# A change to a kernel

A Trainium2 kernel in raw Bass. Each change is traced through the code before it is run; then its result is given, and at the end why.

## The inputs

From the reference program:

~~~python
kernel_name = 'mk_conv_seq_d2_conv_nchw64_4b49e2'
~~~

The reference program's inputs, by name, type and shape:

~~~text
x: float32 [8, 64, 128, 128]
L0_conv_Wq: float32 [64, 64]
L0_conv_bq: float32 [64]
L0_conv_Wk: float32 [64, 64]
L0_conv_bk: float32 [64]
L0_conv_dw0: float32 [64, 1, 5, 1]
L0_conv_bdw0: float32 [64]
L0_conv_pw0: float32 [64, 64]
L0_conv_bpw0: float32 [64]
L0_conv_g0: float32 [64]
L0_conv_be0: float32 [64]
L0_conv_dw1: float32 [64, 1, 1, 5]
L0_conv_bdw1: float32 [64]
L0_conv_pw1: float32 [64, 64]
L0_conv_bpw1: float32 [64]
L0_conv_g1: float32 [64]
L0_conv_be1: float32 [64]
L0_conv_Wh: float32 [64, 128]
L0_conv_bh: float32 [64]
L0_conv_Wo: float32 [64, 64]
L0_conv_bo: float32 [64]
L0_conv_Wp: float32 [64, 64]
L0_conv_bp: float32 [64]
L0_conv_gn: float32 [64]
L0_conv_bn_: float32 [64]
L1_conv_in_proj_w: float32 [256, 64]
L1_conv_conv_w: float32 [128, 4]
L1_conv_conv_b: float32 [128]
L1_conv_x_proj_w: float32 [36, 128]
L1_conv_dt_proj_w: float32 [128, 4]
L1_conv_dt_proj_b: float32 [128]
L1_conv_A_log: float32 [128, 16]
L1_conv_D: float32 [128]
L1_conv_out_proj_w: float32 [64, 128]
L1_conv_proj_w: float32 [64, 64]
L1_conv_proj_b: float32 [64]
L1_conv_ln_g: float32 [64]
L1_conv_ln_b: float32 [64]
~~~

## The kernel

This version passes the check below. Parts that the changes do not touch are left out, as marked.

~~~python
import math
from contextlib import ExitStack
import numpy as np
import concourse.bass as bass
from concourse import mybir
F32 = mybir.dt.float32
BF16 = mybir.dt.bfloat16
ALU = mybir.AluOpType
ACT = mybir.ActivationFunctionType
AX = mybir.AxisListType
LN_EXP = "natural_log_exp_and_others"
P = 128
B, C, H, W = 8, 64, 128, 128
HP, WP = H // 2, W // 2
N = HP * WP
TB = 512
NQ = N // TB
KT = N // P
S1_BETWEEN = (1, 2, 4, 5)
S1_EARLY = 12
S1_FIRST = 8
ROW_T = 30
RSTD_T = 16
PADH = HP + 4
D = 128
S = 16
TAPS = 4
EPS = 1e-5
INV_STD = float(1.0 / np.sqrt(1.0 + 1e-5))
TILES = B * H * W // TB
TPI = TILES // B
PAIRS = TPI // 2
HEAD = 64
TAIL = 576
LAYOUT = [
# ... lines 36 to 50 left out
NCOL = _o
def operand(tile, name):
    o, r, c = AT[name]
    return tile[0:r, o:o + c]
def attention_phase(nc, x, small, rows, zn):
    with ExitStack() as ctx:
        def sb(name, shape, dt=F32):
            return ctx.enter_context(nc.sbuf_tensor(name, shape, dt))
        def psum(name):
            return ctx.enter_context(nc.psum_tensor(name, [P, TB], F32))
        def sem(name):
            return ctx.enter_context(nc.semaphore(name))
# ... lines 63 to 160 left out
        def queries(p, ch, lo=0, hi=P):
            return qlast[p][lo:hi, :] if ch == NQ - 1 else qf[lo:hi, ch * TB:ch * TB + TB]
# ... lines 163 to 172 left out
            def load_x(b):
                with sp.Fori(0, 4) as c2:
                    for s in range(2):
                        sp.wait_ge(pooled[s], (b * 4 + c2) * 2)
                        for h in range(2):
                            sp.dma_start(xin[s][64 * h:64 * h + 64, :, :].rearrange("p h w -> p (h w)"),
                                         x[b, :, bass.ds((c2 * 2 + s) * 2048, 2048)]).then_inc(x_in[s], 16)
            def store_zn(b, chunks):
                for j in chunks:
                    s = j % 2
                    sp.wait_ge(zn_ready[s], b * (NQ // 2) + j // 2 + 1)
                    dst = zn[bass.ds(HEAD + b * N + j * TB, TB), :]
                    sp.dma_start(dst.rearrange("(q p) c -> p q c", p=P),
                                 znb[s][:, :, :]).then_inc(zn_out[s], 16)
# ... lines 187 to 198 left out
        def _(pool):
# ... lines 200 to 217 left out
            def horizontal(b):
# ... lines 219 to 223 left out
                for ch in range(NQ):
# ... lines 225 to 227 left out
                    for k in range(5):
# ... lines 229 to 232 left out
                        pool.tensor_tensor(to, xh[:, ch * 8:ch * 8 + 8, k:k + WP], tap, ALU.mult)\
                            .then_inc(tap_h if k == 0 else tap_x, 1)
                        if k > 0:
                            pool.wait_ge(tap_x, (b * NQ + ch) * 4 + k)
                            pool.tensor_tensor(yh, yh, to, ALU.add).then_inc(tap_h, 1)
            def rests(b, p):
                for ch in range(NQ):
                    cols = slice(ch * TB, ch * TB + TB)
                    pool.wait_ge(qh_done, b * NQ + ch + 1)
                    pool.wait_ge(ka_done, b * NQ + ch)
                    pool.wait_ge(tap_h, (b + 1) * 5 * NQ)
                    pool.sem_inc(pool_passed, 1)
                    pool.tensor_tensor(qm[:, cols], queries(p, ch), qh[:, cols], ALU.subtract).then_inc(qm_done, 1)
                    pool.wait_ge(kh_done, b * NQ + ch + 1)
                    pool.wait_ge(qm_done, b * NQ + ch + 1)
                    pool.tensor_tensor(ka[p][64:128, cols], kt[p][64:128, cols], ka[p][64:128, cols],
                                       ALU.subtract).then_inc(ka_done, 1)
# ... lines 250 to 262 left out
        def _(dve):
            dve.wait_ge(small_in, 32)
            dve.tensor_scalar(dwq[:, :], w("dw"), 0.25, None, ALU.mult).then_inc(setup_v, 1)
            dve.tensor_scalar(woq[:, 0:C], w("woT"), 0.25, None, ALU.mult).then_inc(setup_v, 1)
            for i in range(2):
                dve.tensor_scalar(sbr[:, i:i + 1], w(f"g{i}"), INV_STD, None, ALU.mult).then_inc(setup_v, 1)
            dve.wait_ge(setup_v, 4)
            for i in range(2):
                dve.tensor_scalar(pws[:, i, :], w(f"pw{i}"), sbr[:, i:i + 1], None, ALU.mult).then_inc(setup_v, 1)
            for i in range(2):
                dve.scalar_tensor_tensor(tbr[:, i, 0:1], w(f"bpw{i}"), sbr[:, i:i + 1], w(f"be{i}"),
                                         ALU.mult, ALU.add).then_inc(setup_v, 1)
            dve.wait_ge(setup_p, 2)
            dve.tensor_scalar(wc[:, :], st[0][:, 0:P], C ** -0.5, None, ALU.mult).then_inc(setup_v, 1)
            dve.tensor_scalar(bqq[:, 0:1], st[1][:, 0:1], w("bh"), C ** -0.5, ALU.add, ALU.mult).then_inc(setup_v, 1)
            dve.tensor_copy(bov[:, 0:C], w("bo")).then_inc(setup_v, 1)
            dve.wait_ge(setup_p, 3)
            dve.tensor_copy(gq[:, :], s1[0][0:64, 0:C - 1]).then_inc(setup_v, 1)
            dve.wait_ge(setup_p, 5)
            dve.tensor_scalar(woq[:, C:2 * C - 1], s1[1][0:64, 0:C - 1], 0.25, None, ALU.mult).then_inc(setup_v, 1)
            dve.tensor_copy(bov[:, C:2 * C - 1], mb[:, 0:C - 1]).then_inc(setup_v, 1)
            def tap(b, ch, k):
                yv = yc[0:64, bass.ds(ch * TB, TB)].rearrange("p (h w) -> p h w", w=WP)
                rows_k = xv[:, bass.ds(ch * 8 + k, 8), :]
                if k == 0:
                    dve.wait_ge(ph_mm, b * NQ)
                    dve.tensor_scalar(yv, rows_k, dwq[0:64, 0:1], None, ALU.mult).then_inc(tap_v, 1)
                else:
                    dve.wait_ge(tap_v, (b * NQ + ch) * 5 + k)
                    dve.scalar_tensor_tensor(yv, rows_k, dwq[0:64, k:k + 1], yv, ALU.mult,
                                             ALU.add).then_inc(tap_v, 1)
            def maximum(g, t):
                kc, qb = t // 4, t % 4
                dve.wait_ge(s1_mm, g * 32 + t + 1)
                dve.tensor_reduce(mpart[:, qb * 8 + kc:qb * 8 + kc + 1], s1[t % 2][:, :], AX.X,
                                  ALU.max).then_inc(s1_max, 1)
                if t == 31:
                    dve.wait_ge(s1_max, g * 32 + 32)
                    dve.wait_ge(mrow_mm, g)
                    dve.tensor_reduce(mq[:, :], mpart[:, :].rearrange("p (q k) -> p q k", k=8), AX.X,
                                      ALU.max).then_inc(mq_done, 1)
            def shift_row(g, par):
                dve.wait_ge(mh_done, g + 1)
                for lo in (32, 96):
                    dve.scalar_tensor_tensor(mneg[par][lo:lo + 32, :], s1[0][lo:lo + 32, :], -1.0,
                                             mneg[par][lo:lo + 32, :], ALU.mult,
                                             ALU.subtract).then_inc(mneg_done, 1)
            def quotients(b, p, j):
                g = b * NQ + j
                dve.wait_ge(zt_mm, g + 1)
                dve.reciprocal(rden[:, :], zt[:, :, C]).then_inc(z_step, 1)
                dve.wait_ge(z_step, g * 9 + 1)
                for qb in range(4):
                    vq = vv[p][:, j * 4 + qb, 0:C]
                    dve.scalar_tensor_tensor(z[:, qb, :], zt[:, qb, 0:C], rden[:, qb:qb + 1], vq,
                                             ALU.mult, ALU.add).then_inc(z_step, 1)
            def moments(g):
                for qb in range(4):
                    dve.wait_ge(z_step, g * 9 + 2 + qb)
                    dve.bn_stats(stats[:, qb, :], z[:, qb, :]).then_inc(z_step, 1)
            def variances(g):
                dve.wait_ge(z_step, g * 9 + 9)
                dve.sem_inc(dve_passed, 1)
                for qb in range(4):
                    dve.bn_aggr(mv[:, qb, :], stats[:, qb, :]).then_inc(var_done, 1)
            def centred(g):
                dve.wait_ge(rstd_done, g + 1)
                dve.wait_ge(var_done, g * 4 + 4)
                for qb in range(4):
                    dve.tensor_scalar(zn1[:, qb, :], z[:, qb, :], mv[:, qb, 0:1], rstd[:, qb:qb + 1],
                                      ALU.subtract, ALU.mult).then_inc(ln_step, 1)
            def normalised(b, j):
                j2, s = j // 2, j % 2
                g = b * NQ + j
                dve.wait_ge(ln_step, g * 5 + 4)
                dve.tensor_tensor(zn2[:, :, :], zn1[:, :, :], w("gn").unsqueeze(1).broadcast_to([P, 4, C]),
                                  ALU.mult).then_inc(ln_step, 1)
                dve.wait_ge(ln_step, g * 5 + 5)
                dve.wait_ge(zn_out[s], (b * (NQ // 2) + j2) * 16)
                dve.tensor_tensor(znb[s][:, :, :], zn2[:, :, :], w("bn").unsqueeze(1).broadcast_to([P, 4, C]),
                                  ALU.add).then_inc(zn_ready[s], 1)
            def mean(b):
                for s in range(2):
                    dve.wait_ge(pooled[s], (b + 1) * 8)
                dve.wait_ge(tg_ready, b * 2 * NQ)
                dve.tensor_reduce(gsum[0:64, :], xv[:, 2:2 + HP, :], AX.XY, ALU.add).then_inc(gap_v, 1)
                dve.wait_ge(gap_v, b * 3 + 1)
                for half in range(2):
                    dve.tensor_scalar(gapf[64 * half:64 * half + 64, :], gsum[0:64, :], 1.0 / (16 * N), None,
                                      ALU.mult).then_inc(gap_v, 1)
            def keys_values(b, p, behind):
                def bias_values(ch):
                    dve.wait_ge(v_mm, b * NQ + ch + 1)
                    dve.tensor_tensor(vv[p][:, ch * 4:ch * 4 + 4, 0:2 * C - 1],
                                      mb[:, 0:4 * (2 * C - 1)].rearrange("p (t c) -> p t c", c=2 * C - 1),
                                      bov[:, :].unsqueeze(1).broadcast_to([P, 4, 2 * C - 1]), ALU.add)\
                       .then_inc(v_done, 1)
# ... lines 360 to 371 left out
                for ch in range(NQ):
# ... lines 373 to 377 left out
                    dve.scalar_tensor_tensor(kb[:, :], st[2 * (ch % 2) + 1][:, :], w("bk"), sg[ch % 2][:, :],
                                             ALU.add, ALU.mult).then_inc(kb_done, 1)
                    dve.wait_ge(kb_done, g + 1)
                    dve.tensor_tensor(kt[p][:, cols], kb[:, :], kt[p][:, cols], ALU.add).then_inc(kf_done, 1)
# ... lines 382 to 420 left out
            def image(b, p, first, more):
                for j in range(NQ):
                    chunk(b, p, j, first, more)
# ... lines 424 to 442 left out
        def _(act):
            def shift(g, par):
                act.wait_ge(mrow_mm, g + 1)
                act.mul(mneg[par][:, :], s1[0][:, :], -1.0).then_inc(mh_done, 1)
            def outputs(g):
                act.wait_ge(pv_mm, (g + 1) * (KT // 2))
                act.wait_ge(zt_mm, g)
                act.copy(osb[:, :], ob[:, :]).then_inc(o_done, 1)
            def rstds(g):
                act.wait_ge(var_done, g * 4 + 4)
                act.activation(lnv[:, :], mv[:, :, 1], ACT.Ln, bias=w("eps")).then_inc(setup_a, 1)
                act.wait_ge(setup_a, g + 1)
                act.activation(rstd[:, :], lnv[:, :], ACT.Exp, scale=-0.5).then_inc(rstd_done, 1)
            def scaled(p, ch, half):
                cols, rows_c, tops = slice(ch * TB, ch * TB + TB), slice(ch * 8, ch * 8 + 8), slice(ch * 8 + 2, ch * 8 + 10)
                lo = 64 * half
                src = xv[:, tops, :] if half == 0 else xh[:, rows_c, 2:2 + WP]
                act.activation(kt[p][lo:lo + 64, cols].rearrange("p (h w) -> p h w", w=WP), src, ACT.Copy,
                               scale=gapf[lo:lo + 64, :]).then_inc(tg_ready, 1)
            def round_keys(b, p, ch):
                act.wait_ge(kf_done, b * NQ + ch + 1)
                act.copy(ka[p][:, ch * TB:ch * TB + TB], kt[p][:, ch * TB:ch * TB + TB]).then_inc(kh_done, 1)
            def keys_queries(b, p):
# ... lines 466 to 471 left out
                for ch in range(NQ):
                    g = b * NQ + ch
                    act.wait_ge(qk_mm, g * 2 + 1)
                    act.wait_ge(kb_done, g - 1) if ch > 0 else act.wait_ge(kb_done, g)
                    act.activation(sg[ch % 2][:, :], st[2 * (ch % 2)][:, :], ACT.Sigmoid, bias=w("bq"))\
                       .then_inc(sig_done, 1)
# ... lines 478 to 513 left out
            def image(b, p, first, more):
                for j in range(NQ):
                    chunk(b, p, j, first, more)
# ... lines 517 to 532 left out
        def _(pe):
# ... lines 534 to 546 left out
            def score_block(g, p, j, t):
                pe.wait_ge(s1_max, g * 32 + t - 1) if t >= 2 else pe.wait_ge(s1_max, g * 32)
                kc, qb = t // 4, t % 4
                q = slice(j * TB + qb * P, j * TB + qb * P + P)
                keys = ka[p][:, kc * TB:kc * TB + TB]
                pe.matmul(s1[t % 2][:, :], qh[:, q], keys, start=True, stop=False)
                pe.matmul(s1[t % 2][:, :], qm[:, q], keys, start=False, stop=True).then_inc(s1_mm, 1)
            def rounded(b, t):
                if t % 4 == 0:
                    if t == 0:
                        pe.wait_ge(qm_done, b * NQ + 1)
                    pe.wait_ge(ka_done, b * NQ + t // 4 + 1)
                    pe.sem_inc(pe_passed, 1)
            def max_rows(g):
                pe.wait_ge(mq_done, g + 1)
                for qb in range(4):
                    mm = pe.matmul(s1[0][:, qb * P:qb * P + P], mq[:, qb:qb + 1].broadcast_to([P, P]), w("ident"),
                                   start=True, stop=True)
                mm.then_inc(mrow_mm, 1)
            def weighted(g, p, k):
                if k == 0:
                    pe.wait_ge(o_done, g)
                pe.wait_ge(exp_done, g * KT + k + 2)
                for half in range(2):
                    mm = pe.matmul(ob[64 * half:64 * half + 64, :], vv[p][:, k + half, C:2 * C],
                                   prob[(k + half) % 8][:, :], start=(k == 0), stop=(k == KT - 2))
                mm.then_inc(pv_mm, 1)
            def project(g):
                pe.wait_ge(o_done, g + 1)
                for qb in range(4):
                    mm = pe.matmul(zt[:, qb, :], osb[:, qb * P:qb * P + P], w("wpX"), start=True, stop=True)
                mm.then_inc(zt_mm, 1)
            def keys_queries(b, p, behind, pq):
                def gates(ch):
                    g = b * NQ + ch
                    cols = slice(ch * TB, ch * TB + TB)
                    pe.wait_ge(tg_ready, g * 2 + 2)
                    pe.wait_ge(kb_done, g - 1 if ch > 0 else g)
                    if ch == 0 and behind is not None:
                        pe.wait_ge(exp_done, behind * KT)
                    pe.sem_inc(pe_passed, 1)
                    for half in range(2):
                        lo = 64 * half
                        pe.matmul(st[2 * (ch % 2) + half][:, :], w("wqk")[lo:lo + 64, :], kt[p][lo:lo + 64, cols],
                                  start=True, stop=True).then_inc(qk_mm, 1)
                def own_values(ch):
                    pe.wait_ge(v_done, b * NQ + ch)
                    if ch == 0 and behind is not None:
                        pe.wait_ge(z_step, (behind - 1) * 9)
                    pe.sem_inc(pe_passed, 1)
                    for t in range(4):
                        o = 2 * WP + (ch * 4 + t) * P
                        mm = pe.matmul(mb[:, t * (2 * C - 1):(t + 1) * (2 * C - 1)], xb[0:64, o:o + P], woq[:, :],
                                       start=True, stop=True)
                    mm.then_inc(v_mm, 1)
                def own_queries(ch):
                    g = b * NQ + ch
                    pe.wait_ge(gelu_done, g + 1)
                    if ch == 0:
                        if behind is not None:
                            pe.wait_ge(o_done, behind)
                    else:
                        pe.wait_ge(qf_done, g)
                    pe.matmul(ob[:, :], wc[:, :], yc[:, ch * TB:ch * TB + TB], start=True,
                              stop=True).then_inc(ph_mm, 1)
# ... lines 612 to 641 left out
            def chunk(b, p, j, first, more):
# ... lines 643 to 646 left out
                fresh = more and j == NQ - 1
                pb, pp = (b, p) if j > 0 else (b - 1, 1 - p)
                blocks, total = 0, S1_EARLY if deferred else 32 if more or j < NQ - 1 else 0
                def ahead(blocks):
                    if fresh:
                        rounded(b + 1, blocks)
                    score_block(g + 1, 1 - p if fresh else p, 0 if fresh else j + 1, blocks)
                pe.wait_ge(mneg_done, g * 2 + 2)
                if fresh:
# ... lines 656 to 660 left out
                def scores(i):
                    banks = [st[(2 * i + half) % 4] for half in range(2)]
                    for half in range(2):
                        lo = 64 * half
                        pe.matmul(banks[half][:, :], erow[lo:lo + 64, :], mneg[par][lo:lo + 64, :],
                                  start=True, stop=False)
                    for half in range(2):
                        lo, t = 64 * half, 2 * i + half
                        pe.matmul(banks[half][:, :], kt[p][lo:lo + 64, t * P:t * P + P],
                                  queries(p, j, lo, lo + 64), start=False, stop=True).then_inc(st_mm, 1)
# ... lines 671 to 702 left out
                    keys_queries(b + 1, 1 - p, g + 1, p)
            def image(b, p, first, more):
                for j in range(NQ):
                    chunk(b, p, j, first, more)
            keys_queries(0, 0, None, None)
            for t in range(24, 32):
                rounded(0, t)
                score_block(0, 0, 0, t)
            max_rows(0)
            image(0, 0, True, True)
            with pe.Fori(0, (B - 2) // 2) as b2:
                for s in range(2):
                    image(b2 * 2 + s + 1, 1 - s, False, True)
            image(B - 1, 1, False, False)
            weighted(B * NQ - 1, 1, KT - 4)
            weighted(B * NQ - 1, 1, KT - 2)
            project(B * NQ - 1)
TAPS_AT = {2: (0, 1), 3: (2, 3), 4: (4, 5), 5: (6,), 6: (7,)}
K = 13
LEAD = 4
AHEAD = 3
LAG = 3
POOL_B = (10, 15)
AT_STEP = {2: 0, 10: 1}
NB = len(POOL_B)
OWN = [n for n in range(S) if n not in POOL_B]
TURN = [n if n in POOL_B else n - LEAD + 0.5 for n in range(S)]
FIRST_AT = [sum(max(0, 1 + math.floor((TURN[n] - other) / S)) for other in TURN) for n in range(S)]
DECAY_AT = [sum(1 + math.floor((TURN[n] - other) / S) for other in TURN) for n in range(S)]
def mamba_phase(nc, zn, crow, small, sel, up, out):
    with ExitStack() as ctx:
        def sb(name, shape, dt=F32):
            return ctx.enter_context(nc.sbuf_tensor(name, shape, dt))
        def psum(name):
            return ctx.enter_context(nc.psum_tensor(name, [P, TB], F32))
        def sem(name):
            return ctx.enter_context(nc.semaphore(name))
        skip = AT["gavg"][0] - P
        wt = sb("m_small", [P, NCOL - skip])
        def w(name):
            o, r, c = AT[name]
            return wt[0:r, 0:P] if name == "ident" else wt[0:r, o - skip:o - skip + c]
        selb = sb("selb", [96, S, P], BF16)
        tapw = sb("tapw", [P, 2, P])
        wdl = sb("wdl", [P, P])
        wg = sb("wg", [64, 64])
        wf = sb("wf", [P, 64])
        pbc = sb("pbc", [64, 1])
# ... lines 751 to 758 left out
        dl = [sb(f"dl{i}", [P, TB]) for i in range(2)]
        du = [sb(f"du{i}", [P, TB]) for i in range(2)]
        bcs = [sb(f"bcs{i}", [96, TB], BF16) for i in range(2)]
        neg = sb("neg", [64, 64], BF16)
        dskip = sb("dskip", [P, P])
        crows = sb("crows", [P, TB])
        ct = crows[96:96 + S + NB, :]
        av = sb("av", [P, TB])
        ev = av
        e1 = sb("e1", [P, TB])
        ed = sb("ed", [P, TB])
        lv = e1
        cv = ed
        l2 = e1
        yb = sb("yb", [P, TB])
        sl = sb("sl", [P, TB])
        sq = sl[0:64, :]
        lnr = sl[64:128, :]
        rs = sb("rs", [64, TB])
        qn = sb("qn", [64, TB])
        so = sb("so", [64, TB])
        ot = [sb(f"ot{i}", [64, TB]) for i in range(2)]
        h = sb("h", [P, S, TB])
        da = sb("da", [P, 8, TB])
        cc = [sb(f"cc{i}", [P, S + NB, TB]) for i in range(2)]
        dbp = sb("dbp", [P, NB, TB])
        pr = sb("pr", [P, 8, TB])
        bbank = [psum(f"bbank{i}") for i in range(4)]
        ybank = psum("ybank")
        pbank = psum("pbank")
        ubank = psum("ubank")
        vbank = psum("vbank")
        small_in = sem("m_small_in")
        pe_passed = sem("m_pe_passed")
        pool_passed = sem("m_pool_passed")
        ini_v = sem("ini_v")
        ini_a = sem("ini_a")
        ini_p = sem("ini_p")
        zw_in = [sem(f"zw_in{i}") for i in range(2)]
        u_mm = sem("u_mm")
        u2_done = sem("u2_done")
        hist_done = sem("hist_done")
        ures_done = sem("ures_done")
        conv_mm = sem("conv_mm")
        z_mm = sem("z_mm")
        xc_done = sem("xc_done")
        sz_done = sem("sz_done")
# ... lines 806 to 823 left out
        dl_done = sem("dl_done")
        du_done = sem("du_done")
        bb_mm = sem("bb_mm")
        db_done = sem("db_done")
        dbp_done = sem("dbp_done")
        b_in = [sem(f"b_in{i}") for i in range(2)]
        da_done = sem("da_done")
        scan_done = sem("scan_done")
        prod_done = sem("prod_done")
        sum_mm = sem("sum_mm")
        yb_done = sem("yb_done")
# ... lines 835 to 844 left out
        @block.sync
        def _(sp):
            sp.dma_start(wt[:, 0:P], small[:, 0:P]).then_inc(small_in, 16)
            sp.dma_start(wt[:, P:], small[:, P + skip:NCOL]).then_inc(small_in, 16)
            sp.dma_start(selb[:, :, :].rearrange("p n m -> p (n m)"), sel).then_inc(small_in, 16)
            def load(tau, t, par):
                for k in range(3):
                    sp.dma_start(zw[par][:, k, :], zn[bass.ds(HEAD + tau * P + 64 * (k - 1), P), :])\
                      .then_inc(zw_in[par], 16)
                sp.dma_start(upw[par][:, :], up[bass.ds(t * P, P), :]).then_inc(zw_in[par], 16)
            def spread(tau, par, count, first):
                sp.wait_ge(ct_done, tau + 1)
                sp.dma_start(crow[par, :].rearrange("(n t) -> n t", t=TB), ct)\
                  .then_inc(c_out[par], 16)
                if not first:
                    sp.wait_ge(prod_done, (tau - 1) * S)
                sp.wait_ge(c_out[par], count * 16)
                for k in range(4):
                    sp.dma_start(cc[par][:, 4 * k:4 * k + 4, :].rearrange("p n t -> p (n t)"),
                                 crow[par:par + 1, 4 * k * TB:(4 * k + 4) * TB].broadcast_to([P, 4 * TB]))\
                      .then_inc(c_in[par][k], 16)
                if not first:
                    sp.wait_ge(dbp_done, (tau - 1) * NB)
                sp.dma_start(cc[par][:, S:S + NB, :].rearrange("p n t -> p (n t)"),
                             crow[par:par + 1, S * TB:(S + NB) * TB].broadcast_to([P, NB * TB]))\
                  .then_inc(b_in[par], 16)
            sp.sem_inc(out_dma[1], 16)
            load(0, 0, 0)
            load(1, 1, 1)
            for tau in (0, 1):
                spread(tau, tau, 1, True)
                sp.wait_ge(u_mm, tau + 1)
                load(tau + 2, tau + 2, tau)
            with sp.Fori(0, B) as b:
                with sp.Fori(0, PAIRS) as i:
                    for s in range(2):
                        g = b * TPI + i * 2 + s
                        spread(g + 2, s, b * PAIRS + i + 2, False)
                        sp.wait_ge(u_mm, g + 3)
                        load(g + 4, i * 2 + s + 4, s)
                        sp.wait_ge(add_done, g + 2)
                        sp.dma_start(out[b, :, bass.ds((i * 2 + s) * TB, TB)], ot[s][:, :])\
                          .then_inc(out_dma[s], 16)
            for s in range(2):
# ... lines 889 to 895 left out
        def _(pool):
            def prep(n, tau, par):
                if n == 7:
                    pool.wait_ge(ev_done, tau + 1)
                    pool.wait_ge(ed_done, tau + 1)
                    pool.wait_ge(l2_done, tau)
                    pool.sem_inc(pool_passed, 1)
                    pool.tensor_tensor(cv[:, :], ed[:, :], ev[:, :], ALU.subtract).then_inc(cv_done, 1)
                if n == 8:
                    pool.wait_ge(cv_done, tau + 1)
                    pool.wait_ge(lv_done, tau + 1)
                    pool.wait_ge(dl_done, tau)
                    pool.tensor_tensor(l2[:, :], lv[:, :], cv[:, :], ALU.subtract).then_inc(l2_done, 1)
                if n == 12:
                    pool.wait_ge(dl_done, tau + 1)
                    pool.wait_ge(xc_done, tau + 1)
                    pool.tensor_tensor(du[par][:, :], dl[par][:, :], xc[par][:, :], ALU.mult).then_inc(du_done, 1)
            def post(n, g, s, k):
                if n == 4:
                    residual(g, 1 - s, k)
            def residual(g, par, k):
                pool.wait_ge(so_done, g + 1)
                pool.wait_ge(ures_done, g)
                pool.wait_ge(out_dma[par], k * 16)
                pool.tensor_tensor(ot[par][:, :], so[:, :], ures[par][:, :], ALU.add).then_inc(add_done, 1)
            def inputs(k, g, par, count, first):
                pool.wait_ge(b_in[par], count * 16)
                if not first:
                    pool.wait_ge(scan_done, (g - 1) * S + POOL_B[k] + 1)
                pool.tensor_tensor(dbp[:, k, :], cc[par][:, S + k, :], du[par][:, :], ALU.mult).then_inc(dbp_done, 1)
            def step(n, g, par, count, first):
                c = g * S + n
                if n in AT_STEP:
                    inputs(AT_STEP[n], g, par, count, first)
                if n % 4 == 0:
                    pool.wait_ge(c_in[par][n // 4], count * 16)
                pool.wait_ge(scan_done, c + 1)
                if not first or n >= 8:
                    pool.wait_ge(sum_mm, c - 7)
                pool.tensor_tensor(pr[:, n % 8, :], h[:, n, :], cc[par][:, n, :], ALU.mult).then_inc(prod_done, 1)
            for n in range(K):
                prep(n, 0, 0)
            for n in range(K):
                step(n, 0, 0, 1, True)
                prep(n, 1, 1)
            with pool.Fori(0, B) as b:
                with pool.Fori(0, PAIRS) as i:
                    for s in range(2):
                        g = b * TPI + i * 2 + s
                        for n in range(K, S):
                            step(n, g, s, None, False)
                        for n in range(K):
                            step(n, g + 1, 1 - s, b * PAIRS + i + s + 1, False)
                            post(n, g, s, b * PAIRS + i)
                            prep(n, g + 2, s)
            residual(TILES, 1, TILES // 2)
        @block.vector
        def _(dve):
            dve.memset(h[:, :, TB - 1:TB], 0.0).then_inc(ini_v, 1)
            dve.memset(qn[:, :], 0.0).then_inc(ini_v, 1)
            dve.memset(ures[1][:, :], 0.0).then_inc(ini_v, 1)
            dve.wait_ge(small_in, 48)
            dve.tensor_tensor(tapw[:, 0, :], w("inT")[:, 0:P], w("tapA"), ALU.mult).then_inc(ini_v, 1)
            dve.tensor_tensor(tapw[:, 1, :], w("inT")[:, 0:P], w("tapB"), ALU.mult).then_inc(ini_v, 1)
            dve.wait_ge(ini_a, 1)
            dve.tensor_scalar(a[:, :], aexp[:, :], -1.0, None, ALU.mult).then_inc(ini_v, 1)
            dve.wait_ge(ini_p, 3)
            dve.tensor_copy(wdl[:, :], bbank[0][:, 0:P]).then_inc(ini_v, 1)
            dve.tensor_copy(wg[:, :], bbank[1][0:64, 0:64]).then_inc(ini_v, 1)
            dve.tensor_copy(pbc[:, :], bbank[2][0:64, 0:1]).then_inc(ini_v, 1)
            dve.wait_ge(ini_p, 4)
            dve.tensor_copy(wf[:, :], bbank[3][:, 0:64]).then_inc(ini_v, 1)
            dve.tensor_scalar(neg[:, :], w("ident")[0:64, 0:64], -1.0, None, ALU.mult).then_inc(ini_v, 1)
            dve.tensor_scalar(dskip[:, :], w("ident"), w("Dv"), None, ALU.mult).then_inc(ini_v, 1)
            dve.memset(u2[0][0:64, 0:2], 0.0).then_inc(ini_v, 1)
            dve.memset(u2[0][64:128, 0:3], 0.0).then_inc(ini_v, 1)
            def prep(n, tau, par, first):
                if n == 11:
                    dve.wait_ge(rv_done, tau + 1)
                    dve.wait_ge(l2_done, tau + 1)
                    if not first:
                        dve.wait_ge(da_done, (tau - 2) * S + max(DECAY_AT))
                        dve.wait_ge(du_done, tau - 1)
                    dve.tensor_tensor(dl[par][:, :], l2[:, :], vbank[:, :], ALU.add).then_inc(dl_done, 1)
            def post(n, g, s):
                if n == 3:
                    dve.wait_ge(sum_mm, (g + 1) * S)
                    dve.wait_ge(pc_mm, g)
                    dve.wait_ge(sz_done, g + 1)
                    dve.tensor_tensor(yb[:, :], ybank[:, :], sz[s][:, :], ALU.mult).then_inc(yb_done, 1)
                if n == 12:
                    dve.wait_ge(rs_done, g + 1)
                    dve.wait_ge(so_done, g + 1)
                    dve.scalar_tensor_tensor(qn[:, :], pbank[0:64, :], pbc[:, :], rs[:, :], ALU.add,
                                             ALU.mult).then_inc(qn_done, 1)
            def inputs(n, g, par):
                if n in POOL_B:
                    return
                dve.wait_ge(bb_mm, g * len(OWN) + OWN.index(n) + 1)
                if n == 0:
                    dve.wait_ge(du_done, g + 1)
                dve.tensor_tensor(bbank[n % 4][:, :], bbank[n % 4][:, :], du[par][:, :], ALU.mult)\
                   .then_inc(db_done, 1)
            def step(n, g, par, first):
                c = g * S + n
                if n < S - 1:
                    inputs(n + 1, g, par)
                else:
                    inputs(0, g + 1, 1 - par)
                if n in POOL_B:
                    dve.wait_ge(dbp_done, g * NB + POOL_B.index(n) + 1)
                else:
                    dve.wait_ge(db_done, g * len(OWN) + OWN.index(n) + 1)
                dve.wait_ge(da_done, FIRST_AT[n] if isinstance(g, int) else g * S + DECAY_AT[n])
                if not first:
                    dve.wait_ge(prod_done, c - S + 1)
                if n in POOL_B:
                    decay, inp = bbank[n % 4][:, :], dbp[:, POOL_B.index(n), :]
                else:
                    decay, inp = da[:, n % 8, :], bbank[n % 4][:, :]
                dve.tensor_tensor_scan(h[:, n, :], decay, inp, h[:, n, TB - 1:TB],
                                       ALU.mult, ALU.add).then_inc(scan_done, 1)
            for n in range(K):
                prep(n, 0, 0, True)
            inputs(0, 0, 0)
            for n in range(K):
                step(n, 0, 0, True)
                prep(n, 1, 1, True)
            with dve.Fori(0, B) as b:
                with dve.Fori(0, PAIRS) as i:
                    for s in range(2):
                        g = b * TPI + i * 2 + s
                        for n in range(K, S):
                            step(n, g, s, True)
                        for n in range(K):
                            step(n, g + 1, 1 - s, False)
                            post(n, g, s)
                            prep(n, g + 2, s, False)
        @block.scalar
        def _(act):
# ... lines 1036 to 1039 left out
            def prep(n, tau, par, count, start, first):
                if n == -1:
                    if not start:
                        act.wait_ge(u2_done, tau * 2)
                        if not first:
                            act.wait_ge(conv_mm, tau - 1)
                            act.wait_ge(z_mm, tau - 1)
                            act.wait_ge(ures_done, tau - 1)
                        act.copy(u2[par][0:64, 0:2], u2[1 - par][0:64, TB:TB + 2]).then_inc(hist_done, 1)
                        act.copy(u2[par][64:128, 0:3], u2[1 - par][64:128, TB:TB + 3]).then_inc(hist_done, 1)
                    act.wait_ge(u_mm, tau + 1)
                    act.copy(u2[par][0:64, 2:2 + TB], ubank[0:64, :]).then_inc(u2_done, 1)
                    if not start:
                        act.wait_ge(hist_done, tau * 2)
                    act.copy(u2[par][64:128, 3:3 + TB], ubank[64:128, :]).then_inc(u2_done, 1)
                if n == 1:
                    act.wait_ge(conv_mm, tau + 1)
                    if not first:
                        act.wait_ge(sum_mm, (tau - 2) * S + 1)
                        act.wait_ge(du_done, tau - 1)
                    act.activation(xc[par][:, :], vbank[:, :], ACT.Silu, bias=w("convb")).then_inc(xc_done, 1)
                    if not start:
                        act.wait_ge(z_mm, tau)
                        if not first:
                            act.wait_ge(yb_done, tau - 2)
                        act.activation(sz[1 - par][:, :], ubank[:, :], ACT.Silu).then_inc(sz_done, 1)
                    if not first:
                        finish(tau - 2)
                    act.preload_act_table_set(LN_EXP)
                if n == 4:
                    act.wait_ge(v_mm, tau + 1)
                    act.wait_ge(cv_done, tau)
                    act.activation(av[:, :], vbank[:, :], ACT.Abs, bias=w("dtb")).then_inc(abs_done, 1)
                    act.wait_ge(bc_mm, tau + 1)
                    if not first:
                        act.wait_ge(bb_mm, (tau - 1) * len(OWN))
                    act.copy(bcs[par][:, :], ubank[0:96, :]).then_inc(hi_done, 1)
                    act.wait_ge(abs_done, tau + 1)
                    act.activation(ev[:, :], av[:, :], ACT.Exp, scale=-1.0).then_inc(ev_done, 1)
                    if not start:
                        act.wait_ge(c_out[1 - par], count * 16)
                    act.copy(ct, ubank[96:96 + S + NB, :]).then_inc(ct_done, 1)
                    act.wait_ge(ev_done, tau + 1)
                    act.wait_ge(dl_done, tau)
                    act.activation(e1[:, :], ev[:, :], ACT.Identity, bias=1.0).then_inc(e1_done, 1)
                    act.wait_ge(l2_done, tau)
                    act.wait_ge(e1_done, tau + 1)
                    act.activation(ed[:, :], e1[:, :], ACT.Identity, bias=-1.0).then_inc(ed_done, 1)
                    act.wait_ge(ed_done, tau + 1)
                    act.activation(lv[:, :], e1[:, :], ACT.Ln).then_inc(lv_done, 1)
                if n == 5:
                    act.activation(vbank[:, :], vbank[:, :], ACT.Relu, bias=w("dtb")).then_inc(rv_done, 1)
                if n == 7:
                    act.wait_ge(rest_mm, tau + 1)
                    act.copy(bcs[par][0:64, :], ubank[0:64, :]).then_inc(mid_done, 1)
                if n == 10:
                    act.wait_ge(last_mm, tau + 1)
                    act.copy(bcs[par][0:32, :], ubank[0:32, :]).then_inc(bcs_done, 1)
            def finish(g):
                act.wait_ge(qn_done, g)
                act.wait_ge(add_done, g)
                act.activation(so[:, :], qn[:, :], ACT.Silu, bias=w("lnb"), scale=w("lng")).then_inc(so_done, 1)
            def post(n, g, s):
                if n == -2:
                    act.wait_ge(u2_done, g * 2 + 2)
                    act.wait_ge(add_done, g)
                    act.copy(ures[s][:, :], u2[s][0:64, 2:2 + TB]).then_inc(ures_done, 1)
                if n == 8:
                    act.wait_ge(pc_mm, g + 1)
                    act.wait_ge(var_mm, g)
                    act.activation(sq, pbank[0:64, :], ACT.Square, bias=pbc[:, :]).then_inc(sq_done, 1)
                if n == 11:
                    act.wait_ge(var_mm, g + 1)
                    act.activation(lnr, pbank[64:128, :], ACT.Ln, bias=w("eps")[64:128, :])\
                       .then_inc(lnr_done, 1)
                    act.wait_ge(lnr_done, g + 1)
                    act.wait_ge(qn_done, g)
                    act.activation(rs[:, :], lnr, ACT.Exp, scale=-0.5).then_inc(rs_done, 1)
            def decay(n, g, par, first):
                c = g * S + n
                if n == 0:
                    act.wait_ge(dl_done, g + 1)
                if n in POOL_B:
                    if not first or n >= 4:
                        act.wait_ge(scan_done, c - 3)
                    to = bbank[n % 4][:, :]
                else:
                    if not first or n >= 8:
                        act.wait_ge(scan_done, c - 7)
                    to = da[:, n % 8, :]
                act.activation(to, dl[par][:, :], ACT.Exp, scale=a[:, n:n + 1]).then_inc(da_done, 1)
            def step(n, g, par, first):
                if n in POOL_B:
                    decay(n, g, par, first)
                if n + LEAD < S:
                    if n + LEAD not in POOL_B:
                        decay(n + LEAD, g, par, first)
                else:
                    decay(n + LEAD - S, g + 1, 1 - par, False)
            for n in range(-3, K):
                prep(n, 0, 0, None, True, True)
            for n in range(LEAD):
                decay(n, 0, 0, True)
            for n in (-3, -2, -1):
                prep(n, 1, 1, 1, False, True)
            for n in range(K):
                step(n, 0, 0, True)
                prep(n, 1, 1, 1, False, True)
            with act.Fori(0, B) as b:
                with act.Fori(0, PAIRS) as i:
                    for s in range(2):
                        g = b * TPI + i * 2 + s
                        for n in range(K, S):
                            step(n, g, s, False)
                            post(n - S, g, s)
                            prep(n - S, g + 2, s, b * PAIRS + i + s + 1, False, False)
                        for n in range(K):
                            step(n, g + 1, 1 - s, False)
                            post(n, g, s)
                            prep(n, g + 2, s, b * PAIRS + i + s + 1, False, False)
            finish(TILES)
        @block.tensor
        def _(pe):
            pe.wait_ge(small_in, 48)
            pe.matmul(bbank[0][:, 0:P], w("xpdt"), w("dtT"), start=True, stop=True).then_inc(ini_p, 1)
            pe.matmul(bbank[1][0:64, 0:64], w("proj"), w("cent"), start=True, stop=True).then_inc(ini_p, 1)
            pe.matmul(bbank[2][0:64, 0:1], w("cent"), w("projb"), start=True, stop=True).then_inc(ini_p, 1)
            pe.wait_ge(ini_v, 9)
            pe.matmul(bbank[3][:, 0:64], w("outp"), wg[:, :], start=True, stop=True).then_inc(ini_p, 1)
            pe.wait_ge(ini_v, 14)
            def prep(n, tau, par, count, start=False):
                if n == -3:
                    pe.wait_ge(zw_in[par], count * 64)
                    pe.wait_ge(bcs_done, tau)
                    pe.wait_ge(ct_done, tau)
                    pe.sem_inc(pe_passed, 1)
                    for k, lo, hi in ((0, 0, P), (1, P, 3 * P), (2, 3 * P, 4 * P)):
                        for half in range(2):
                            mm = pe.matmul(ubank[64 * half:64 * half + 64, lo:hi], zw[par][:, k, :],
                                           upw[par][:, lo:hi], start=True, stop=True)
                    mm.then_inc(u_mm, 1)
                if n == 0:
                    pe.wait_ge(u2_done, tau * 2 + 2)
                    pe.wait_ge(dl_done, tau)
                    pe.matmul(vbank[:, :], tapw[:, 0, :], u2[par][:, 2:2 + TB], start=True, stop=False)
                    pe.matmul(vbank[:, :], tapw[:, 1, :], u2[par][:, 0:TB], start=False, stop=True)\
                      .then_inc(conv_mm, 1)
                    if not start:
                        pe.matmul(ubank[:, :], w("inT")[0:64, P:2 * P], u2[1 - par][0:64, 2:2 + TB], start=True,
                                  stop=True).then_inc(z_mm, 1)
                if n == 3:
                    pe.wait_ge(xc_done, tau + 1)
                    pe.matmul(vbank[:, :], wdl[:, :], xc[par][:, :], start=True, stop=True).then_inc(v_mm, 1)
                    pe.wait_ge(sz_done, tau)
                    pe.matmul(ubank[:, :], w("xpT"), xc[par][:, :], start=True, stop=True).then_inc(bc_mm, 1)
                if n == 6:
                    pe.wait_ge(hi_done, tau + 1)
                    pe.sem_inc(pe_passed, 1)
                    pe.matmul(ubank[0:64, :], neg[:, :], bcs[par][0:64, :], start=False, stop=True,
                              skip_group_check=True).then_inc(rest_mm, 1)
                if n == 9:
                    pe.wait_ge(mid_done, tau + 1)
                    pe.sem_inc(pe_passed, 1)
                    pe.matmul(ubank[0:32, :], neg[0:32, 0:32], bcs[par][0:32, :], start=False, stop=True,
                              skip_group_check=True).then_inc(last_mm, 1)
            def post(n, g):
                if n == 5:
                    pe.wait_ge(yb_done, g + 1)
                    pe.wait_ge(qn_done, g)
                    pe.matmul(pbank[0:64, :], wf[:, :], yb[:, :], start=True, stop=True).then_inc(pc_mm, 1)
                if n == 8:
                    pe.wait_ge(sq_done, g + 1)
                    pe.wait_ge(rs_done, g)
                    pe.sem_inc(pe_passed, 1)
                    pe.matmul(pbank[64:128, :], w("gavg"), sq, start=True, stop=True).then_inc(var_mm, 1)
            def spread_b(n, g, par, first):
                if n in POOL_B:
                    return
                if n == 0:
                    pe.wait_ge(bcs_done, g + 1)
                    pe.wait_ge(mid_done, g + 1)
                if not first or n >= 4:
                    pe.wait_ge(scan_done, g * S + n - 3)
                pe.matmul(bbank[n % 4][:, :], selb[:, n, :], bcs[par][:, :], start=True, stop=True)\
                  .then_inc(bb_mm, 1)
            def add_state(n, g, par=None):
                if n == 0:
                    pe.wait_ge(yb_done, g)
                    pe.wait_ge(xc_done, g + 1)
                    pe.matmul(ybank[:, :], dskip[:, :], xc[par][:, :], start=True, stop=False)
                pe.wait_ge(prod_done, g * S + n + 1)
                pe.matmul(ybank[:, :], w("ident"), pr[:, n % 8, :], start=False, stop=(n == S - 1))\
                  .then_inc(sum_mm, 1)
            def step(n, g, par, first):
                if n + AHEAD < S:
                    spread_b(n + AHEAD, g, par, first)
                else:
                    spread_b(n + AHEAD - S, g + 1, 1 - par, False)
                if n >= LAG:
                    if n > LAG:
                        if n == LAG + 1:
                            add_state(0, g, par)
                        add_state(n - LAG, g)
                elif not first:
                    add_state(n - LAG + S, g - 1)
            for n in range(-3, K):
                prep(n, 0, 0, 1, True)
# ... lines 1247 to 1250 left out
            for n in range(K):
                step(n, 0, 0, True)
                prep(n, 1, 1, 1)
            with pe.Fori(0, B) as b:
                with pe.Fori(0, PAIRS) as i:
                    for s in range(2):
                        g = b * TPI + i * 2 + s
                        for n in range(K, S):
                            step(n, g, s, False)
                            prep(n - S, g + 2, s, b * PAIRS + i + 2)
                        for n in range(K):
                            step(n, g + 1, 1 - s, False)
                            prep(n, g + 2, s, b * PAIRS + i + 2)
                            post(n, g)
def program(nc, x, small, sel, up, rows, out):
    zn = nc.dram_tensor("zn_tokens", (HEAD + B * N + TAIL, C), F32, kind="Internal").ap()
    crow = nc.dram_tensor("c_rows", (2, (S + NB) * TB), F32, kind="Internal").ap()
    attention_phase(nc, x, small, rows, zn)
    mamba_phase(nc, zn, crow, small, sel, up, out)
def upsampling():
    pos = np.arange(2 * HP, dtype=np.float32) * np.float32((HP - 1) / (2 * HP - 1))
    lo = np.floor(pos).astype(np.int32)
    hi = np.minimum(lo + 1, HP - 1)
    f = pos - lo.astype(np.float32)
    m = np.zeros((2 * HP, HP), np.float32)
    for i in range(2 * HP):
        m[i, lo[i]] += 1 - f[i]
        m[i, hi[i]] += f[i]
    return m
def centred_basis():
    q = np.zeros((C, C - 1))
    for j in range(1, C):
        q[:j, j - 1] = 1 / np.sqrt(j * (j + 1))
        q[j, j - 1] = -j / np.sqrt(j * (j + 1))
    return q.astype(np.float32)
# ... lines 1286 to 1290 left out
        for r, first in enumerate((-1, 0, 0, 1)):
# ... lines 1292 to 1306 left out
def kernel(**inputs):
# ... lines 1308 to 1348 left out
    args = [nc.dram_tensor(n, v.shape, mybir.dt.from_np(v.dtype), kind="ExternalInput").ap()
            for n, v in arrays.items()]
    out = nc.dram_tensor("out", (B, C, H * W), F32, kind="ExternalOutput").ap()
# ... lines 1352 to 1355 left out
~~~

## The check

Each version is built for the chip and then run in the instruction-level simulator with its race detector on. The run must end, and the outputs must be finite and agree with the reference within bounds. A version can fail by a data race, a semaphore race, a deadlock, NaN or inf, wrong values, a read of memory that it has not written, or a refusal by the build. The simulator fills memory that was never written with NaN and refuses most reads of bytes that still belong to an earlier tile. The race detector takes semaphore waits and drains, with what follows from them, as order. Queue order serves between TensorE's matmuls and transposes, except in the row-tile case below; on another engine it does not order a compute instruction's write after an earlier compute instruction's read, whatever the distance. It also counts as data races, when nothing orders them, two engines on one PSUM bank and 32-partition quadrant, reads included; two matmuls from different row tiles of one tiling mode into one bank and quadrant; and two Pool instructions in which different Q7 cores both read or both write the same 16 partitions, the cores being counted from each operand's start partition. A wait on an engine's compute instruction covers its earlier compute instructions. Most reads of SBUF or PSUM bytes last written under another tensor's name are refused, padding included.

## Change 1, to the kernel above

~~~diff
--- before.py
+++ after.py
@@ -721,12 +721,12 @@
 K = 13
 LEAD = 4
 AHEAD = 3
-LAG = 3
-POOL_B = (10, 15)
-AT_STEP = {2: 0, 10: 1}
+LAG = 4
+POOL_B = (8, 12, 15)
+AT_STEP = {0: 0, 2: 1, 10: 2}
 NB = len(POOL_B)
 OWN = [n for n in range(S) if n not in POOL_B]
-TURN = [n if n in POOL_B else n - LEAD + 0.5 for n in range(S)]
+TURN = [n - 1 if n in POOL_B else n - LEAD + 0.5 for n in range(S)]
 FIRST_AT = [sum(max(0, 1 + math.floor((TURN[n] - other) / S)) for other in TURN) for n in range(S)]
 DECAY_AT = [sum(1 + math.floor((TURN[n] - other) / S) for other in TURN) for n in range(S)]
 def mamba_phase(nc, zn, crow, small, sel, up, out):
@@ -781,7 +781,6 @@
         h = sb("h", [P, S, TB])
         da = sb("da", [P, 8, TB])
         cc = [sb(f"cc{i}", [P, S + NB, TB]) for i in range(2)]
-        dbp = sb("dbp", [P, NB, TB])
         pr = sb("pr", [P, 8, TB])
         bbank = [psum(f"bbank{i}") for i in range(4)]
         ybank = psum("ybank")
@@ -863,8 +862,6 @@
                     sp.dma_start(cc[par][:, 4 * k:4 * k + 4, :].rearrange("p n t -> p (n t)"),
                                  crow[par:par + 1, 4 * k * TB:(4 * k + 4) * TB].broadcast_to([P, 4 * TB]))\
                       .then_inc(c_in[par][k], 16)
-                if not first:
-                    sp.wait_ge(dbp_done, (tau - 1) * NB)
                 sp.dma_start(cc[par][:, S:S + NB, :].rearrange("p n t -> p (n t)"),
                              crow[par:par + 1, S * TB:(S + NB) * TB].broadcast_to([P, NB * TB]))\
                   .then_inc(b_in[par], 16)
@@ -920,19 +917,23 @@
                 pool.tensor_tensor(ot[par][:, :], so[:, :], ures[par][:, :], ALU.add).then_inc(add_done, 1)
             def inputs(k, g, par, count, first):
                 pool.wait_ge(b_in[par], count * 16)
-                if not first:
-                    pool.wait_ge(scan_done, (g - 1) * S + POOL_B[k] + 1)
-                pool.tensor_tensor(dbp[:, k, :], cc[par][:, S + k, :], du[par][:, :], ALU.mult).then_inc(dbp_done, 1)
+                pool.wait_ge(du_done, g + 1)
+                pool.tensor_tensor(cc[par][:, S + k, :], cc[par][:, S + k, :], du[par][:, :],
+                                   ALU.mult).then_inc(dbp_done, 1)
             def step(n, g, par, count, first):
                 c = g * S + n
                 if n in AT_STEP:
                     inputs(AT_STEP[n], g, par, count, first)
-                if n % 4 == 0:
+                if n % 2 == 0:
+                    return
+                if n % 4 == 1:
                     pool.wait_ge(c_in[par][n // 4], count * 16)
                 pool.wait_ge(scan_done, c + 1)
                 if not first or n >= 8:
                     pool.wait_ge(sum_mm, c - 7)
-                pool.tensor_tensor(pr[:, n % 8, :], h[:, n, :], cc[par][:, n, :], ALU.mult).then_inc(prod_done, 1)
+                pair = slice((n - 1) % 8, (n - 1) % 8 + 2)
+                pool.tensor_tensor(pr[:, pair, :], h[:, n - 1:n + 1, :], cc[par][:, n - 1:n + 1, :], ALU.mult)\
+                    .then_inc(prod_done, 2)
             for n in range(K):
                 prep(n, 0, 0)
             for n in range(K):
@@ -943,7 +944,7 @@
                     for s in range(2):
                         g = b * TPI + i * 2 + s
                         for n in range(K, S):
-                            step(n, g, s, None, False)
+                            step(n, g, s, b * PAIRS + i + 1, False)
                         for n in range(K):
                             step(n, g + 1, 1 - s, b * PAIRS + i + s + 1, False)
                             post(n, g, s, b * PAIRS + i)
@@ -1010,7 +1011,7 @@
                 if not first:
                     dve.wait_ge(prod_done, c - S + 1)
                 if n in POOL_B:
-                    decay, inp = bbank[n % 4][:, :], dbp[:, POOL_B.index(n), :]
+                    decay, inp = bbank[n % 4][:, :], cc[par][:, S + POOL_B.index(n), :]
                 else:
                     decay, inp = da[:, n % 8, :], bbank[n % 4][:, :]
                 dve.tensor_tensor_scan(h[:, n, :], decay, inp, h[:, n, TB - 1:TB],
@@ -1129,8 +1130,8 @@
                     to = da[:, n % 8, :]
                 act.activation(to, dl[par][:, :], ACT.Exp, scale=a[:, n:n + 1]).then_inc(da_done, 1)
             def step(n, g, par, first):
-                if n in POOL_B:
-                    decay(n, g, par, first)
+                if n + 1 in POOL_B:
+                    decay(n + 1, g, par, first)
                 if n + LEAD < S:
                     if n + LEAD not in POOL_B:
                         decay(n + LEAD, g, par, first)
~~~

### Trace

1. The diff, hunk by hunk.
 - Constants: `LAG` 3→4, `POOL_B` (10,15)→(8,12,15), `AT_STEP` {0:0, 2:1, 10:2}, `TURN` of a Pool state n→n-1. NB becomes 3 and `OWN` has 13 entries. `ct`, `crow`, `cc`, `FIRST_AT`, `DECAY_AT`, and the `bb_mm`, `db_done` and `dbp_done` counts follow.
 - `dbp` removed.
 - `spread`: the `dbp_done` wait removed before the DMA into `cc[par][:, S:]`.
 - Pool `inputs`: in place in `cc`, waits `du_done`, drops its `scan_done` wait. Pool `step`: only odd n, pairs, `prod_done` +2, `c_in` waited at n%4==1.
 - Pool loop: count for n=13..15 is `b*PAIRS+i+1`.
 - Vector scan reads `cc[par][:, S+idx]`.
 - Scalar `step` issues `decay(n+1)` for Pool states.

2. Space and shapes. `cc` goes from 2·18·2048 = 73728 to 2·19·2048 = 77824 bytes per partition, +4096. `dbp` gave back 2·2048 = 4096. Net zero. `ct` is `crows[96:115]`, copied from `ubank[96:115]`, inside 128 rows. The host side that fills `xpT` and `sel` is left out (`constants`, `kernel`), so rows 112..114 of the projection are not judged.

3. Decay order. At Scalar step m, `decay(m+1)` for a Pool state has turn m, then `decay(m+4)` has turn m+0.5. The new TURN gives 8→7, 12→11, 15→14, and the others n-3.5. No ties. For n=15: 16 decays plus next-tile decays 0 and 1 (turns 12.5, 13.5), so DECAY_AT[15]=18. The queue at step 14 has issued decay(0) at step 12, decay(1) at step 13, then decay(15), before decay(2). It matches. For n=0, turn -3.5: state 15 of tile g-1 at -2 comes later and is subtracted by the floor of -17.5/16 = -2. In tile 0, `FIRST_AT` clips that at zero. The `dl` wait on `max(DECAY_AT)`=18 covers decay(15) of tile tau-2.

4. PSUM banks. Does an earlier decay hit a bank still in use? State 8 uses bank 0 and waits `scan_done` c-3, so scan 4 is done, bank 0's last user. State 12 waits scan 8. Next tile's `spread_b(0)` waits `g*S-3`, so scan 12. State 15, bank 3, waits scan 11; next `spread_b(3)` waits scan 15. Vector `inputs` skips Pool states. The `da` slots 0, 4 and 7 are merely used less; `decay(0)` of the next tile waits scan 8, later than scan 0. Closed.

5. Matmul and copy counts. `bb_mm` and `db_done` use `len(OWN)` and `OWN.index(n)`; PE issues 13 per tile in OWN order. Scalar's `bb_mm >= (tau-1)*13` before `bcs` covers tiles to tau-2.

6. Products. n=1: slots 0:2, n=7: 6:8, n=9: 0:2, n=15: 6:8. The wait `scan_done >= c+1` covers scans n-1 and n. `sum_mm >= c-7` covers sum c-8, and in-order matmul completion covers c-9. In tile 0 at n=9 the wait is 2: sums 0 and 1. Per tile 8·2=16 increments, so `g*S+n+1` still indexes; an even state's odd threshold is met by its pair. The Trainium skill says compute semaphores go by 1 as a summary rule; does +2 break something? Every waiter uses `wait_ge`, so a jump over an odd value is harmless, and only Pool increments `prod_done`. Whether a builder refuses a compute increment of 2 is not shown; it remains a small risk.

7. `c_in`: for odd n, (n-1)//4 == n//4, and waits at 1, 5, 9, 13 precede each group's reads. n=13 now falls in the K..S loop: tile g=2m+s, parity s, is the (m+1)-th fill, count `b*PAIRS+i+1`. Right. For g+1: s=0 gives m+1, s=1 gives m+2. Right.

8. In-place inputs. Who writes `cc[par][:, S+k]` before the read? The DMA, waited through `b_in`. `du` of tile g comes from Pool's own prep 12, waited by `du_done >= g+1`. The Vector scan waits `dbp_done >= g*3+idx+1`; Pool does k=0,1,2 at steps 0,2,10 in that order. Both inputs are SBUF, legal for Pool, and each core stays on its own partitions.

9. Does the DMA of tile tau overwrite inputs of tau-2 still being scanned? `spread` waits `prod_done >= (tau-1)*S`. The last product of tile tau-2 (n=15) waited `scan_done` for scan 15, hence all reads at 8, 12 and 15; the multiplies precede it in Pool. Closed by that wait.

10. `du[par]` write-after-read on Pool: k=2 reads it at step 10 of tile g; prep 12 of tau=g+2 overwrites it during tile g+1. Scan 15 of tile g waits for that multiply's `dbp_done`, and Pool later waits `scan_done` in tile g+1 before prep 12. A semaphore chain exists.

11. `h`: Vector scans 0..12 wait `prod_done >= c-S+1`, which means the whole pair. Scans 13..15 have no such wait; `post(3)` has already waited `sum_mm` for all 16 sums of the previous tile. Closed.

12. `crow[par]` is rewritten for tau+2 after only `ct_done`. The loads of tile tau must be over. Step 4 of Scalar no longer issues decay(8), and its scan wait is gone. Is the chain lost? Scalar's `prep(4)` waits `v_mm >= tau+3`; that matmul follows PE step 3 of tile tau+1, which now does `add_state(15)` with `prod_done >= (tau+1)*S`. Those products waited all four `c_in`, and the inputs waited `b_in`. The LAG of 4 still places it before `prep(3)`. Closed.

13. Deadlock with pairs and LAG 4. PE: n=4 none, n=5 adds 0 and 1, n=15 adds 11, next tile n=0..3 add 12..15. PE step n needs product n-4, at most scan n-3; `spread_b(n+3)` already needs scan n-1 where n+3 is OWN. Pool n=9 needs sum 1, at PE step 5, which needs `yb_done` of the previous tile, from Vector `post(3)`, which needs sum 15 at PE step 3, which needs Pool step 15 of the previous tile. That needs sum 7 at PE step 11. No cycle. Next tile: Pool n=1 needs sum 9 (PE 13), n=3 sum 11 (PE 15), n=5 sum 13 (PE 1), n=7 sum 15 (PE 3, which needs scan 2). Vector scan 15 needs Pool step 10, behind step 9 with scan 9. Vector `inputs(0,g+1)` needs `du`, Pool prep 12 after product n=11, which needs scan 11 and sum 3. Pool step 0 needs `b_in` for its tile; SP issues it after the products of two tiles back and `ct_done` from one tile back. No cycle.

14. Ends. Tile TILES runs to n=12: Pool products reach 12 states (0..11), PE adds up to state 8, needing the pair (8,9). SP's last spread waits `prod_done >= TILES*S`, reached. `xc` is read by `add_state(0)` at PE step 5 and rewritten after `sum_mm >= (tau-2)*S+1`. Covered. SP's closing waits are partly left out.

15. Weighing. No printed line yields a fault. The riskiest new access is the DMA over the in-place inputs without a `dbp_done` wait, closed by `sp.wait_ge(prod_done, (tau - 1) * S)`. The residual risk is the +2 increment and the unseen host packing for three B rows. The forecast is a pass.

Verdict before the run: it passes the check (chance of passing: 85 in 100).

### Result

The version passed the check. It also gave the right result on a Trainium2 chip.

## Why change 1 passed

A near version failed with a data race:

~~~text
RaceCondition: Single-core race (core 0)
READ(du0) without proper synchronization with prior op WRITE(du0) which is Pool instruction #923, but this READ is only synchronized with Pool instructions through #922.
Prior Instruction I-22575 :  PL TensorTensor wait:S[xc_done]>=1 out=[dt.float32@du0_set:[[512, 128], [1, 512]]] in=[dt.float32@dl0_set:[[512, 128], [1, 512]], dt.float32@xc0_set:[[512, 128], [1, 512]]] op=AluOpType.mult  update:S[du_done]++1
[cut]
~~~

From that version to this one:

~~~diff
--- before.py
+++ after.py
@@ -918,4 +918,5 @@
             def inputs(k, g, par, count, first):
                 pool.wait_ge(b_in[par], count * 16)
+                pool.wait_ge(du_done, g + 1)
                 pool.tensor_tensor(cc[par][:, S + k, :], cc[par][:, S + k, :], du[par][:, :],
                                    ALU.mult).then_inc(dbp_done, 1)
~~~

The easiest place to break was tile 0's first in-place multiply. `AT_STEP` now puts `inputs(0, ...)` at Pool step 0, right after prep 12 wrote `du[0]` on the same queue. The check's rule decides it: among compute instructions queue order serves only between TensorE's matmuls and transposes, except in the row-tile case, so Pool needs a semaphore wait or an explicit drain between its write and its read. `pool.wait_ge(du_done, g + 1)` supplies it.

The near version lacks only that line. Its message names the write of `du0` as Pool #923 (out `du0`, in `dl0` and `xc0`, `S[xc_done]>=1`), with the read ordered only through #922. The message does not print the reader; it is likely the `cc` multiply for k=0 in tile 0.

In the earlier kernel that multiply sat at step 2, behind Pool's `scan_done` waits of steps 0 and 1. The first scan follows Vector's `inputs(0, 0, 0)`, which waits `du_done`. Later tiles stay covered this way: Pool's product at n=15 waits scan 15, and Vector issues `inputs(0, g + 1, 1 - par)`, with its `du_done` wait, before that scan. Only tile 0 was bare.

The `dbp_done` wait removed from `spread` is covered by `sp.wait_ge(prod_done, (tau - 1) * S)`, which the earlier kernel already had: the last product follows scan 15, so `cc[par][:, S:]` has been read. The near version on a chip: not run.

The trace in hindsight. The forecast was right. Step 8 decided it: it asks who writes `du` before the in-place multiply and closes on `du_done >= g+1`, the exact line the near version lacks. It does not say that Pool's queue order would not have served, nor that only tile 0 depends on the line. Step 9 closes the DMA overwrite correctly.

The recount gives DECAY_AT[15] = 18, 13 OWN states and 16 product increments per tile, as written.

The pass settles two open doubts: the `prod_done` increment of 2 in step 6 is accepted by the build and worked on the chip, and the left-out host packing for three B rows in step 2 gives right values.

To carry over. When a Pool read is moved earlier in a software pipeline, find which semaphore wait stood between it and Pool's own write of that operand, and check the first tile separately, because the steady loop may carry a chain that the prologue lacks.
